# A change to a kernel

A Trainium2 kernel in raw Bass. Each change is traced through the code before it is run; then its result is given, and at the end why.

## The inputs

From the reference program:

~~~python
kernel_name = 'mk_xattn_ffn_d1_seqx_r4_d457e2'
~~~

The reference program's inputs, by name, type and shape:

~~~text
x: float32 [4, 512, 512]
ctx_1024: float32 [4, 512, 256]
L0_xattn_Wq: float32 [128, 256]
L0_xattn_bq: float32 [128]
L0_xattn_Wk: float32 [128, 256]
L0_xattn_bk: float32 [128]
L0_ffn_gate_w: float32 [8, 512]
L0_ffn_w_gate: float32 [8, 512, 352]
L0_ffn_w_up: float32 [8, 512, 352]
L0_ffn_w_down: float32 [8, 352, 512]
L0_ffn_sw_gate: float32 [512, 1408]
L0_ffn_sw_up: float32 [512, 1408]
L0_ffn_sw_down: float32 [1408, 512]
L0_ffn_shared_gate_w: float32 [512, 1]
~~~

## The kernel

This version passes the check below. Parts that the changes do not touch are left out, as marked.

~~~python
from contextlib import ExitStack
import concourse.bass as bass
from concourse import mybir
ALU = mybir.AluOpType
ACT = mybir.ActivationFunctionType
AX = mybir.AxisListType
F32 = mybir.dt.float32
F16 = mybir.dt.float16
BF16 = mybir.dt.bfloat16
P = 128
HI, LO = 0, 1
PAIRS = ((HI, HI), (HI, LO), (LO, HI))
# ... lines 13 to 26 stand in the diff
    (4, "gate"): [("x", 1)],
    (4, "up"): [("x", 2)],
    (4, "down"): [("x", 3)],
    (5, "gate"): [("attn", 0)],
    (5, "up"): [("attn", 1)],
    (5, "down"): [("attn", 2)],
    (6, "gate"): [("attn", 3)],
    (6, "up"): [("mix", 0)],
    (6, "down"): [("mix", 1)],
    (7, "gate"): [("mix", 2)],
    (7, "up"): [("mix", 3)],
    (7, "down"): [("stats2", 0)],
    (8, "start"): [("norm2", 0)],
    (8, "up"): [("h", 0)],
    (8, "down"): [("h", 1)],
    (9, "gate"): [("h", 2)],
# ... lines 43 to 49 stand in the diff
def build_xattn_moe(nc, x, ctx_in, w_q, b_q, w_k, b_k, gate_w, w_gate, w_up, w_down,
                    sw_gate, sw_up, sw_down, shared_gate_w, out, combine_dram):
    B, S, H = x.shape
    C = ctx_in.shape[2]
    E, _, I = w_gate.shape
    IS = sw_gate.shape[1]
    D = w_q.shape[0]
    RT = S // P
    KC = H // P
    CC = C // P
    EG = IS // I
    NG = E // EG + 1
    UT = IS // P
    NL = E + 1
    NC = NG * EG
    assert D == P and S == H and EG * I == IS and UT * P == IS and E % EG == 0
    EPS = 1e-5
    ATT_SCALE = 1024.0
    TURNS = CC + 3 * KC
    pieces = []
    for j in range(UT):
# ... lines 71 to 82 left out
    with ExitStack() as stack:
        def sb(name, shape, dt):
            return stack.enter_context(nc.sbuf_tensor(name, shape, dt))
        def sem(name):
            return stack.enter_context(nc.semaphore(name))
        bank = [stack.enter_context(nc.psum_tensor(f"bank{i}", [P, 512], F32)) for i in range(8)]
        gate_ps, up_ps, out_ps = bank[2], bank[3], bank[4:8]
        def att_bank(b, stage, i):
            if isinstance(b, int) and b == 0:
                first = {"ctx": 0, "qk": 2, "energy": 4, "x": 0, "attn": 4, "mix": 0, "h": 4, "logits": 0, "combine": 1}
                return bank[first[stage] + i]
            return bank[1] if stage == "combine" else bank[i % 2]
        rows = sb("rows", [P, B * RT * H], F32)
        hT = sb("hT", [P, 2, KC, B * S], F16)
        weights = sb("weights", [P, UT, 2, 3, 512], BF16)
        staging = sb("staging", [P, 2, 3, 512], F32)
        ctx_sb = sb("ctx_sb", [P, RT, C], F32)
        normed = sb("normed", [P, RT, H], F32)
        xnT = sb("xnT", [P, 2, KC, S], F16)
        expo = sb("expo", [P, RT, S], F32)
        combineT = sb("combineT", [NC, S], F32)
        attn_space = sb("attn_space", [P, 2 * RT * S], F16)
        attnT = attn_space[:, :].rearrange("p (a t n) -> p a t n", a=2, t=RT)
# ... lines 106 to 113 left out
        wqk = sb("wqk", [P, 2, C], F32)
        wqkT = sb("wqkT", [P, 2, CC, P], F32)
        bqk = sb("bqk", [P, 2], F32)
        gw_rows = combineT[0:NL, :]
        gw_rest = sb("gw_rest", [P, 2, KC, NL], F32)
        gw3 = sb("gw3", [P, KC, 3, NL], BF16)
        ident = sb("ident", [P, P], F32)
        before = sb("before", [P, E, E], F32)
        minus_half = sb("minus_half", [P, RT], F32)
        stats = sb("stats", [P, 2, RT, 6], F32)
# ... lines 124 to 127 left out
        exp_sum = sb("exp_sum", [P, RT], F32)
        sum_scaled = sb("sum_scaled", [P, RT], F32)
        inv_sum = sb("inv_sum", [P, RT], F32)
        logits = sb("logits", [P, RT, NL], F32)
        top = sb("top", [P, RT], F32)
        exp_in = sb("exp_in", [P, RT, NL], F32)
        exp_out = sb("exp_out", [P, RT, NL], F32)
        soft_sum = sb("soft_sum", [P, RT], F32)
        soft_inv = sb("soft_inv", [P, RT], F32)
        probs = sb("probs", [P, RT, E], F32)
        compared = wqk[:, :, :].rearrange("p a (t e j) -> p a t e j", t=RT, e=E)
        greater, equal = compared[:, 0], compared[:, 1]
        rank = sb("rank", [P, RT, E], F32)
        top_sum = sb("top_sum", [P, RT], F32)
        top_inv = sb("top_inv", [P, RT], F32)
        gate_den = sb("gate_den", [P, RT], F32)
        gate_val = sb("gate_val", [P, RT], F32)
        combine = sb("combine", [P, RT, NC], F32)
# ... lines 146 to 152 stand in the diff
        consts_zeroed, consts_ready = sem("consts_zeroed"), sem("consts_ready")
        wqk_turned, wqkT_ready = sem("wqk_turned"), sem("wqkT_ready")
        gw_turned, gw_step = sem("gw_turned"), sem("gw_step")
        stats_done, aggr_done = [sem("stats_done1"), sem("stats_done2")], [sem("aggr_done1"), sem("aggr_done2")]
        var_ready, rstd_ready = [sem("var_ready1"), sem("var_ready2")], [sem("rstd_ready1"), sem("rstd_ready2")]
        normed_ready = [sem("normed_ready1"), sem("normed_ready2")]
        turned = sem("turned")
        ctxT_ready, qk_done, qk_ready = sem("ctxT_ready"), sem("qk_done"), sem("qk_ready")
        xhi_ready, xlo_ready = sem("xhi_ready"), sem("xlo_ready")
        energy_done, max_ready, exp_done = sem("energy_done"), sem("max_ready"), sem("exp_done")
        sum_ready, inv_ready = sem("sum_ready"), sem("inv_ready")
        attn_ready = sem("attn_ready")
        ahi_ready, alo_ready = sem("ahi_ready"), sem("alo_ready")
        mix_done, added = sem("mix_done"), sem("added")
        hhi_ready, hlo_ready = sem("hhi_ready"), sem("hlo_ready")
        logits_done, logits_read = sem("logits_done"), sem("logits_read")
        r_step, exp_in_ready, r_exp = sem("r_step"), sem("exp_in_ready"), sem("r_exp")
        combine_ready, combine_turned, combineT_ready = sem("combine_ready"), sem("combine_turned"), sem("combineT_ready")
        high_split, split = sem("high_split"), sem("split")
# ... lines 172 to 178 stand in the diff
        def turn_count(b, stage):
            return b * TURNS + {"ctx": 0, "x": CC, "attn": CC + KC, "h": CC + 2 * KC}[stage]
        block = stack.enter_context(nc.Block())
        @block.sync
        def _(sp):
            rows_t = rows[:, :].rearrange("p (t h) -> p t h", h=H)
# ... lines 185 to 198 stand in the diff
                    sp.wait_ge(split, n - 1)
                slot = n % 2
                if g < NG - 1:
                    for kind, w in ((GATE, w_gate), (UP, w_up)):
                        dst = staging[:, slot, kind, :].rearrange("p (k u) -> p k u", k=KC)
                        for p0, p1, e in pieces[j]:
                            u0 = j * P + p0 - e * I
                            src = w[g * EG + e, :, u0:u0 + p1 - p0].rearrange("(k p) u -> p k u", p=P)
                            sp.dma_start(dst[:, :, p0:p1], src).then_inc(staged[slot], 16)
                    src = w_down.rearrange("e i h -> (e i) h")[(g * UT + j) * P:(g * UT + j + 1) * P, :]
                else:
                    for kind, w in ((GATE, sw_gate), (UP, sw_up)):
                        sp.dma_start(staging[:, slot, kind, :].rearrange("p (k u) -> p k u", k=KC),
                                     w[:, j * P:(j + 1) * P].rearrange("(k p) u -> p k u", p=P)
                                     ).then_inc(staged[slot], 16)
                    src = sw_down[j * P:(j + 1) * P, :]
                sp.dma_start(staging[:, slot, DOWN, :], src).then_inc(staged[slot], 16)
            def load_group(g):
                for j in range(UT):
                    load_unit_tile(g, j)
            def share_combine(b):
                sp.wait_ge(combineT_ready, b + 1)
                sp.dma_start(combine_dram[:, b * S:(b + 1) * S], combineT[:, :]).then_inc(combine_stored, 16)
                sp.wait_ge(combine_stored, 16 * (b + 1))
            def load_combine(g, t):
                n = g * B + t
                if n:
# ... lines 226 to 232 stand in the diff
            for j in range(EARLY, UT):
                load_unit_tile(0, j)
            for t in range(1, B):
# ... lines 236 to 249 stand in the diff
            nc.gpsimd.memset(before[:, :, :], 1.0).then_inc(consts_zeroed, 1)
            nc.gpsimd.memset(minus_half[:, :], -0.5).then_inc(consts_ready, 1)
            pool.wait_ge(consts_zeroed, 2)
            nc.gpsimd.affine_select(out=ident[:, :], in_=ident[:, :], compare_op=ALU.not_equal, fill=1.0,
                                    base=0, pattern=[[-1, P]], channel_multiplier=1).then_inc(consts_ready, 1)
            nc.gpsimd.affine_select(out=before[:, :, :], in_=before[:, :, :], compare_op=ALU.is_gt, fill=0.0,
                                    base=0, pattern=[[1, E], [-1, E]], channel_multiplier=0).then_inc(consts_ready, 1)
            arrived = [0, 0]
            def split_unit_tile(g, j):
                slot = (g * UT + j) % 2
                n_dmas = 3 if g == NG - 1 else 1 + 2 * len(pieces[j])
# ... lines 261 to 267 stand in the diff
                                        ALU.subtract).then_inc(split, 1)
            def inverse_deviation(which, b):
                pool.wait_ge(var_ready[which], b + 1)
                nc.gpsimd.tensor_tensor(rstd[:, which, :], var_eps[:, which, :], minus_half[:, :],
# ... lines 272 to 281 stand in the diff
                split_unit_tile(0, j)
            inverse_deviation(1, 1)
            for b in range(2, B):
                inverse_deviation(0, b)
                inverse_deviation(1, b)
            for g in range(1, NG):
                for j in range(UT):
                    split_unit_tile(g, j)
        @block.scalar
        def _(act):
            def load_context(b):
                src = ctx_in[0] if isinstance(b, int) else ctx_in[bass.ds(b, 1)].rearrange("b s c -> (b s) c")
                act.dma_start(ctx_sb[:, :, :], src.rearrange("(t p) c -> p t c", p=P)).then_inc(ctx_loaded, 16)
            def context_turned(b, c):
                act.wait_ge(turned, turn_count(b, "ctx") + c + 1)
                nc.scalar.copy(ctxT[:, c, :], att_bank(b, "ctx", c)[:, :]).then_inc(ctxT_ready, 1)
            def project(b, i):
                act.wait_ge(qk_done, 2 * b + i + 1)
                nc.scalar.activation((qT, kT)[i], att_bank(b, "qk", i)[:, :], ACT.Identity,
                                     bias=bqk[:, i:i + 1]).then_inc(qk_ready, 1)
            def exponential(b, n):
                act.wait_ge(max_ready, RT * b + n + 1)
                nc.scalar.activation(expo[:, n, :], att_bank(b, "energy", n)[:, :], ACT.Exp,
                                     bias=neg_max[:, n:n + 1],
                                     accum_out=exp_sum[:, n:n + 1]).then_inc(exp_done, 1)
            def x_high(b, c):
                act.wait_ge(turned, turn_count(b, "x") + c + 1)
                nc.scalar.copy(xnT[:, HI, c, :], att_bank(b, "x", c)[:, :]).then_inc(xhi_ready, 1)
            def attn_high(b, c):
                act.wait_ge(turned, turn_count(b, "attn") + c + 1)
                nc.scalar.copy(attnT[:, HI, c, :], att_bank(b, "attn", c)[:, :]).then_inc(ahi_ready, 1)
            def h_high(b, c):
                act.wait_ge(turned, turn_count(b, "h") + c + 1)
                nc.scalar.copy(hT[:, HI, c, bass.ds(b * S, S)], att_bank(b, "h", c)[:, :]).then_inc(hhi_ready, 1)
            def router_exp(b):
                act.wait_ge(exp_in_ready, b + 1)
                nc.scalar.activation(exp_out[:, :, :], exp_in[:, :, :], ACT.Exp).then_inc(r_exp, 1)
            load_context(0)
# ... lines 320 to 328 stand in the diff
                exponential(0, n)
            for c in range(KC):
                x_high(0, c)
            for c in range(KC):
                attn_high(0, c)
            for c in range(KC):
                h_high(0, c)
            router_exp(0)
            def attention(j, point, b):
                for stage, i in AT_POINT.get((j, point), ()):
                    if stage == "load":
                        load_context(b)
                    elif stage == "ctx":
                        context_turned(b, i)
                    elif stage == "qk":
                        project(b, i)
                    elif stage == "energy":
                        exponential(b, i)
                    elif stage == "x":
                        x_high(b, i)
                    elif stage == "attn":
                        attn_high(b, i)
                    elif stage == "h":
                        h_high(b, i)
                    elif stage == "logits":
                        router_exp(b)
            def ffn_block(n, b=None):
                def beside(j, point):
                    if b is not None:
                        attention(j, point, b)
                for j in range(UT):
                    beside(j, "start")
                    act.wait_ge(gate_done, n * UT + j + 1)
                    act.wait_ge(prod_ready, n * UT + PRIME + j)
                    nc.scalar.activation(silu_sb[:, :], gate_ps[:, :], ACT.Silu).then_inc(silu_ready, 1)
# ... lines 364 to 370 stand in the diff
                ffn_block(t, t + 1)
            with act.Fori(B - 1, NG * B) as n:
                ffn_block(n)
        @block.vector
        def _(dve):
            def statistics(which, b):
                if which == 1:
                    dve.wait_ge(added, RT * b + RT)
                    nc.vector.memset(carrier[:, 1:2], 0.0)
# ... lines 380 to 385 stand in the diff
                    op = nc.vector.bn_aggr(mean_var[:, which, i, :], stats[:, which, i, :])
                op.then_inc(aggr_done[which], 1)
                dve.wait_ge(aggr_done[which], b + 1)
                nc.vector.tensor_scalar(var_eps[:, which, :], mean_var[:, which, :, 1], EPS, None,
                                        ALU.add).then_inc(var_ready[which], 1)
            def normalize(which, b):
                dve.wait_ge(rstd_ready[which], b + 1)
# ... lines 393 to 399 stand in the diff
                                        ALU.subtract).then_inc(xlo_ready, 1)
            def row_max(b, n):
# ... lines 402 to 417 stand in the diff
                                        ALU.subtract).then_inc(alo_ready, 1)
            def add_mix(b, i):
                dve.wait_ge(mix_done, RT * b + i + 1)
                nc.vector.scalar_tensor_tensor(out=row_tile(b, i), in0=att_bank(b, "mix", i)[:, :],
                                               scalar=1.0 / ATT_SCALE, in1=row_tile(b, i),
                                               op0=ALU.mult, op1=ALU.add).then_inc(added, 1)
            def h_low(b, c):
                dve.wait_ge(hhi_ready, KC * b + c + 1)
                cols = bass.ds(b * S, S)
                nc.vector.tensor_tensor(hT[:, LO, c, cols], att_bank(b, "h", c)[:, :], hT[:, HI, c, cols],
                                        ALU.subtract).then_inc(hlo_ready, 1)
            def step(op, b, k):
                op.then_inc(r_step, 1)
                dve.wait_ge(r_step, ROUTE_STEPS * b + k)
            def over_tile(a):
                return a[:, :].unsqueeze(2).broadcast_to([P, RT, E])
            def read_logits(b):
                dve.wait_ge(logits_done, b + 1)
                parts = att_bank(b, "logits", 0)[:, 0:RT * 3 * NL].rearrange("p (t a e) -> p t e a", t=RT, a=3)
                nc.vector.tensor_reduce(logits[:, :, :], parts, AX.X, ALU.add).then_inc(logits_read, 1)
                dve.wait_ge(logits_read, b + 1)
                step(nc.vector.tensor_reduce(top[:, :], logits[:, :, 0:E], AX.X, ALU.max), b, 1)
                nc.vector.tensor_scalar(exp_in[:, :, E], logits[:, :, E], -1.0, None, ALU.mult)
                nc.vector.tensor_tensor(exp_in[:, :, 0:E], logits[:, :, 0:E], over_tile(top),
                                        ALU.subtract).then_inc(exp_in_ready, 1)
            def route(b):
                dve.wait_ge(r_exp, b + 1)
                nc.vector.tensor_scalar(gate_den[:, :], exp_out[:, :, E], 1.0, None, ALU.add)
                step(nc.vector.tensor_reduce(soft_sum[:, :], exp_out[:, :, 0:E], AX.X, ALU.add), b, 2)
                nc.vector.reciprocal(gate_val[:, :], gate_den[:, :])
                step(nc.vector.reciprocal(soft_inv[:, :], soft_sum[:, :]), b, 3)
# ... lines 449 to 460 stand in the diff
                                             .broadcast_to([P, RT, E * E]), ALU.mult), b, 6)
                step(nc.vector.tensor_tensor(greater.rearrange("p t e j -> p (t e j)"),
                                             greater.rearrange("p t e j -> p (t e j)"),
                                             equal.rearrange("p t e j -> p (t e j)"), ALU.add), b, 7)
                step(nc.vector.tensor_reduce(rank[:, :, :], greater, AX.X, ALU.add), b, 8)
                step(nc.vector.scalar_tensor_tensor(out=rank[:, :, :], in0=rank[:, :, :], scalar=TOP_K - 0.5,
                                                    in1=probs[:, :, :], op0=ALU.is_lt, op1=ALU.mult), b, 9)
                step(nc.vector.tensor_reduce(top_sum[:, :], rank[:, :, :], AX.X, ALU.add), b, 10)
                step(nc.vector.reciprocal(top_inv[:, :], top_sum[:, :]), b, 11)
                nc.vector.tensor_tensor(combine[:, :, 0:E], rank[:, :, :], over_tile(top_inv),
# ... lines 471 to 478 stand in the diff
            dve.sem_inc(down_done, PRIME)
            dve.sem_inc(block_summed, PRIME)
            dve.wait_ge(x0_loaded, 16)
            statistics(0, 0)
            normalize(0, 0)
            gw_ps = bank[3][:, 0:KC * NL].rearrange("p (k e) -> p k e", k=KC)
# ... lines 485 to 489 left out
            nc.vector.tensor_copy(gw3[:, :, 1, :], gw_rest[:, 0, :, :]).then_inc(gw_step, 1)
            dve.wait_ge(gw_step, 3)
            nc.vector.tensor_tensor(gw_rest[:, 1, :, :], gw_rest[:, 0, :, :], gw3[:, :, 1, :],
                                    ALU.subtract).then_inc(gw_step, 1)
            dve.wait_ge(gw_step, 4)
# ... lines 495 to 515 stand in the diff
                    if stage == "stats1":
                        statistics(0, b)
                    elif stage == "norm1":
                        normalize(0, b)
# ... lines 520 to 526 stand in the diff
                        attn_low(b, i)
                    elif stage == "mix":
                        add_mix(b, i)
                    elif stage == "stats2":
                        statistics(1, b)
                    elif stage == "norm2":
                        normalize(1, b)
                    elif stage == "h":
                        h_low(b, i)
                    elif stage == "logits":
# ... lines 537 to 544 stand in the diff
                        attention(j, point, b)
                for j in range(UT):
                    beside(j, "start")
                    beside(j, "gate")
                    dve.wait_ge(up_done, n * UT + j + 1)
                    dve.wait_ge(silu_ready, n * UT + PRIME + j + 1)
                    if j > 0:
                        dve.wait_ge(hid_lo, n * UT + j)
# ... lines 553 to 558 stand in the diff
                            op = nc.vector.tensor_tensor(prod[a:z, :], prod[a:z, :], combine_b[a:z, e, :], ALU.mult)
                    op.then_inc(scaled, 1)
                    beside(j, "up")
                    dve.wait_ge(hid_hi, n * UT + j + 1)
# ... lines 563 to 574 stand in the diff
        def _(pe):
            def turn_context(b, c):
                if c == 0:
                    pe.wait_ge(ctx_loaded, 16 * b + 16)
                if not isinstance(b, int):
                    pe.wait_ge((logits_read, combineT_ready)[c], b)
                for i in range(RT):
                    op = nc.tensor.transpose(att_bank(b, "ctx", c)[:, i * P:(i + 1) * P],
                                             ctx_sb[:, i, c * P:(c + 1) * P], ident[:, :])
                op.then_inc(turned, 1)
            def project(b, i):
                pe.wait_ge(ctxT_ready, CC * b + CC)
                for c in range(CC):
                    op = nc.tensor.matmul(att_bank(b, "qk", i)[:, :], wqkT[:, i, c, :], ctxT[:, c, :],
                                          start=(c == 0), stop=(c == CC - 1))
                op.then_inc(qk_done, 1)
            def energy(b, n):
                if n == 0:
                    pe.wait_ge(qk_ready, 2 * b + 2)
                elif n >= 2 and not isinstance(b, int):
                    pe.wait_ge(exp_done, RT * b + n - 1)
                nc.tensor.matmul(att_bank(b, "energy", n)[:, :], qT[:, n * P:(n + 1) * P], kT,
# ... lines 597 to 603 stand in the diff
                    else:
                        pe.wait_ge(xlo_ready, KC * b + c - 1)
                for i in range(RT):
                    op = nc.tensor.transpose(att_bank(b, "x", c)[:, i * P:(i + 1) * P],
                                             normed[:, i, c * P:(c + 1) * P], ident[:, :])
# ... lines 609 to 615 stand in the diff
                    else:
                        pe.wait_ge(alo_ready, KC * b + c - 1)
                for m in range(RT):
# ... lines 619 to 624 stand in the diff
                    pe.wait_ge(alo_ready, RT * b + RT)
# ... lines 626 to 639 stand in the diff
                    op = nc.tensor.transpose(att_bank(b, "h", c)[:, i * P:(i + 1) * P],
                                             normed[:, i, c * P:(c + 1) * P], ident[:, :])
                op.then_inc(turned, 1)
            def router_logits(b):
                pe.wait_ge(hlo_ready, KC * b + KC)
                for i in range(RT):
                    for c in range(KC):
                        for part in (HI, LO):
                            op = nc.tensor.matmul(att_bank(b, "logits", 0)[:, i * 3 * NL:(i + 1) * 3 * NL],
                                                  hT[:, part, c, bass.ds(b * S + i * P, P)],
                                                  gw3[:, c, :, :].rearrange("p a e -> p (a e)"),
                                                  start=(c == 0 and part == HI), stop=(c == KC - 1 and part == LO))
                op.then_inc(logits_done, 1)
            def turn_combine(b):
                pe.wait_ge(combine_ready, b + 1)
                for i in range(RT):
                    op = nc.tensor.transpose(att_bank(b, "combine", 0)[0:NC, i * P:(i + 1) * P],
# ... lines 657 to 663 stand in the diff
                                             wqk[:, i, c * P:(c + 1) * P], ident[:, :])
            op.then_inc(wqk_turned, 1)
            for c in range(CC):
                turn_context(0, c)
            pe.wait_ge(gw_loaded, 32)
            for c in range(KC):
                op = nc.tensor.transpose(bank[3][:, c * NL:(c + 1) * NL], gw_rows[:, c * P:(c + 1) * P],
                                         ident[0:NL, 0:NL])
            op.then_inc(gw_turned, 1)
            pe.wait_ge(wqkT_ready, 1)
            project(0, 0)
            pe.wait_ge(gw_step, 5)
            project(0, 1)
            for n in range(RT):
                energy(0, n)
            for c in range(KC):
# ... lines 680 to 691 stand in the diff
                        turn_context(b, i)
                    elif stage == "qk":
                        project(b, i)
                    elif stage == "energy":
                        energy(b, i)
                    elif stage == "x":
                        turn_x(b, i)
                    elif stage == "attn":
                        turn_attn(b, i)
                    elif stage == "mix":
                        mix(b, i)
                    elif stage == "h":
# ... lines 704 to 711 stand in the diff
                        for s, (wp, hp) in enumerate(PAIRS):
                            op = nc.tensor.matmul(ps[:, :], weights[:, j, wp, kind, c * P:(c + 1) * P],
                                                  hT[:, hp, c, bass.ds(t * S, S)], start=(c == 0 and s == 0),
                                                  stop=(c == KC - 1 and s == len(PAIRS) - 1))
                    return op
# ... lines 717 to 729 stand in the diff
                for j in range(UT):
                    pe.wait_ge(split, g * UT + j + 1)
                    pe.wait_ge(silu_ready, n * UT + PRIME + j)
                    product(GATE, j, gate_ps).then_inc(gate_done, 1)
# ... lines 734 to 739 stand in the diff
                    beside(j, "down")
                for j in range(UT - 2, UT):
# ... lines 742 to 747 stand in the diff
        "L0_ffn_w_gate", "L0_ffn_w_up", "L0_ffn_w_down", "L0_ffn_sw_gate", "L0_ffn_sw_up", "L0_ffn_sw_down",
        "L0_ffn_shared_gate_w"]
# ... lines 750 to 765 left out
~~~

## The check

Each version is built for the chip and then run in the instruction-level simulator with its race detector on. The run must end, and the outputs must be finite and agree with the reference within bounds. A version can fail by a data race, a semaphore race, a deadlock, NaN or inf, wrong values, a read of memory that it has not written, or a refusal by the build. The simulator fills memory that was never written with NaN and refuses most reads of bytes that still belong to an earlier tile.

## Change 1, to the kernel above

~~~diff
--- before.py
+++ after.py
@@ -13,14 +13,14 @@
 TOP_K = 2
 EARLY = 5
 AT_POINT = {
-    (0, "start"): [("load", 0), ("stats1", 0)],
+    (0, "start"): [("load", 0)],
     (0, "up"): [("ctx", 0)],
+    (0, "down"): [("stats1", 0)],
     (1, "gate"): [("ctx", 1)],
     (1, "up"): [("qk", 0)],
-    (1, "down"): [("norm1", 0)],
     (2, "gate"): [("qk", 1)],
     (2, "up"): [("energy", 0)],
-    (2, "down"): [("energy", 1)],
+    (2, "down"): [("energy", 1), ("norm1", 0)],
     (3, "gate"): [("energy", 2)],
     (3, "up"): [("energy", 3)],
     (3, "down"): [("x", 0), ("scale", 0)],
@@ -43,7 +43,6 @@
     (9, "up"): [("h", 3)],
     (9, "down"): [("logits", 0)],
     (10, "gate"): [("route", 0)],
-    (10, "down"): [("combine", 0)],
 }
 ROUTE_STEPS = 11
 GATE, UP, DOWN = 0, 1, 2
@@ -146,7 +145,7 @@
         carrier = sb("carrier", [P, 2], F32)
         x0_loaded, x_rest_loaded = sem("x0_loaded"), sem("x_rest_loaded")
         ctx_loaded = sem("ctx_loaded")
-        wqk_loaded, gw_loaded = sem("wqk_loaded"), sem("gw_loaded")
+        wqk_loaded, bqk_loaded, gw_loaded = sem("wqk_loaded"), sem("bqk_loaded"), sem("gw_loaded")
         staged = [sem("staged0"), sem("staged1")]
         combine_stored = sem("combine_stored")
         combine_loaded, out_stored = sem("combine_loaded"), sem("out_stored")
@@ -172,7 +171,7 @@
         gate_done, up_done, down_done = sem("gate_done"), sem("up_done"), sem("down_done")
         silu_ready, prod_ready = sem("silu_ready"), sem("prod_ready")
         scaled, hid_hi, hid_lo = sem("scaled"), sem("hid_hi"), sem("hid_lo")
-        block_summed = sem("block_summed")
+        out_done, block_summed = sem("out_done"), sem("block_summed")
         PRIME = 1
         def row_tile(b, i):
             return rows[:, bass.ds((b * RT + i) * H, H)]
@@ -185,14 +184,6 @@
             def load_rows(b0, b1, x_sem):
                 sp.dma_start(rows_t[:, b0 * RT:b1 * RT, :],
                              x[b0:b1].rearrange("b (t p) h -> p (b t) h", p=P)).then_inc(x_sem, 16)
-            load_rows(0, 1, x0_loaded)
-            sp.dma_start(wqk[:, 0, :], w_q).then_inc(wqk_loaded, 16)
-            sp.dma_start(wqk[:, 1, :], w_k).then_inc(wqk_loaded, 16)
-            sp.dma_start(bqk[:, 0:1], b_q.rearrange("(p a) -> p a", a=1)).then_inc(wqk_loaded, 16)
-            sp.dma_start(bqk[:, 1:2], b_k.rearrange("(p a) -> p a", a=1)).then_inc(wqk_loaded, 16)
-            sp.dma_start(gw_rows[0:E, :], gate_w).then_inc(gw_loaded, 16)
-            sp.dma_start(gw_rows[E:NL, :], shared_gate_w.rearrange("h a -> a h")).then_inc(gw_loaded, 16)
-            load_rows(1, B, x_rest_loaded)
             def load_unit_tile(g, j):
                 n = g * UT + j
                 if n >= 2:
@@ -226,7 +217,17 @@
                     sp.wait_ge(scaled, UT * n)
                 src = combine_dram[g * EG:(g + 1) * EG, t * S:(t + 1) * S]
                 sp.dma_start(combine_b[:, :, :], src.partition_broadcast(P)).then_inc(combine_loaded, 16)
-            for j in range(EARLY):
+            sp.dma_start(wqk[:, 0, :], w_q).then_inc(wqk_loaded, 16)
+            sp.dma_start(wqk[:, 1, :], w_k).then_inc(wqk_loaded, 16)
+            load_rows(0, 1, x0_loaded)
+            sp.dma_start(bqk[:, 0:1], b_q.rearrange("(p a) -> p a", a=1)).then_inc(bqk_loaded, 16)
+            sp.dma_start(bqk[:, 1:2], b_k.rearrange("(p a) -> p a", a=1)).then_inc(bqk_loaded, 16)
+            sp.dma_start(gw_rows[0:E, :], gate_w).then_inc(gw_loaded, 16)
+            sp.dma_start(gw_rows[E:NL, :], shared_gate_w.rearrange("h a -> a h")).then_inc(gw_loaded, 16)
+            load_unit_tile(0, 0)
+            load_unit_tile(0, 1)
+            load_rows(1, B, x_rest_loaded)
+            for j in range(2, EARLY):
                 load_unit_tile(0, j)
             share_combine(0)
             load_combine(0, 0)
@@ -236,14 +237,18 @@
                 share_combine(t)
                 load_combine(0, t)
             for g in range(1, NG):
-                load_group(g)
-                for t in range(B):
+                for j in range(UT - 2):
+                    load_unit_tile(g, j)
+                load_combine(g, 0)
+                for j in range(UT - 2, UT):
+                    load_unit_tile(g, j)
+                for t in range(1, B):
                     load_combine(g, t)
             for t in range(B):
-                sp.wait_ge(block_summed, PRIME + B * (NG - 1) + t + 1)
-                sp.dma_start(out[t].rearrange("(t p) h -> p t h", p=P),
-                             rows_t[:, t * RT:(t + 1) * RT, :]).then_inc(out_stored, 16)
-            sp.wait_ge(out_stored, 16 * B)
+                for i in range(RT):
+                    sp.wait_ge(block_summed, PRIME + RT * (B * (NG - 1) + t) + i + 1)
+                    sp.dma_start(out[t, i * P:(i + 1) * P, :], row_tile(t, i)).then_inc(out_stored, 16)
+            sp.wait_ge(out_stored, 16 * B * RT)
         @block.gpsimd
         def _(pool):
             nc.gpsimd.memset(ident[:, :], 0.0).then_inc(consts_zeroed, 1)
@@ -261,7 +266,10 @@
                 arrived[slot] += 16 * n_dmas
                 pool.wait_ge(staged[slot], arrived[slot])
                 if g > 0:
-                    pool.wait_ge(down_done, PRIME + UT * (B * g - 1) + j + 1)
+                    if j < UT - 1:
+                        pool.wait_ge(down_done, PRIME + (UT - 1) * (B * g - 1) + j + 1)
+                    else:
+                        pool.wait_ge(block_summed, PRIME + RT * B * g)
                 nc.gpsimd.tensor_copy(weights[:, j, HI, :, :], staging[:, slot, :, :]).then_inc(high_split, 1)
                 pool.wait_ge(high_split, g * UT + j + 1)
                 nc.gpsimd.tensor_tensor(weights[:, j, LO, :, :], staging[:, slot, :, :], weights[:, j, HI, :, :],
@@ -272,10 +280,10 @@
                                         ALU.pow).then_inc(rstd_ready[which], 1)
             pool.wait_ge(consts_ready, 3)
             inverse_deviation(0, 0)
-            for j in range(0, 2):
+            for j in range(0, 3):
                 split_unit_tile(0, j)
             inverse_deviation(1, 0)
-            for j in range(2, EARLY):
+            for j in range(3, EARLY):
                 split_unit_tile(0, j)
             inverse_deviation(0, 1)
             for j in range(EARLY, UT):
@@ -320,9 +328,9 @@
             act.wait_ge(wqk_turned, 1)
             nc.scalar.copy(wqkT[:, :, :, :].rearrange("p a c d -> p (a c d)"),
                            bank[2][:, :]).then_inc(wqkT_ready, 1)
-            act.wait_ge(wqk_loaded, 64)
             for c in range(CC):
                 context_turned(0, c)
+            act.wait_ge(bqk_loaded, 32)
             for i in range(2):
                 project(0, i)
             for n in range(RT):
@@ -364,7 +372,7 @@
                     beside(j, "gate")
                     beside(j, "up")
                     act.wait_ge(scaled, n * UT + j + 1)
-                    act.wait_ge(down_done, n * UT + PRIME + max(0, j - 2))
+                    act.wait_ge(down_done, n * (UT - 1) + PRIME + max(0, j - 2))
                     nc.scalar.copy(hidden[:, j % 3, HI, :], prod[:, :]).then_inc(hid_hi, 1)
                     beside(j, "down")
             with act.Fori(0, B - 1) as t:
@@ -380,6 +388,8 @@
                 for i in range(RT):
                     op = nc.vector.bn_stats(stats[:, which, i, :], row_tile(b, i))
                 op.then_inc(stats_done[which], 1)
+                variance(which, b)
+            def variance(which, b):
                 dve.wait_ge(stats_done[which], b + 1)
                 nc.vector.memset(carrier[:, 0:1], 0.0)
                 for i in range(RT):
@@ -393,7 +403,7 @@
                 for i in range(RT):
                     op = nc.vector.tensor_scalar(normed[:, i, :], row_tile(b, i), mean_var[:, which, i, 0:1],
                                                  rstd[:, which, i:i + 1], ALU.subtract, ALU.mult)
-                op.then_inc(normed_ready[which], 1)
+                    op.then_inc(normed_ready[which], 1)
             def x_low(b, c):
                 dve.wait_ge(xhi_ready, KC * b + c + 1)
                 nc.vector.tensor_tensor(xnT[:, LO, c, :], att_bank(b, "x", c)[:, :], xnT[:, HI, c, :],
@@ -402,16 +412,16 @@
                 dve.wait_ge(energy_done, RT * b + n + 1)
                 nc.vector.tensor_reduce(neg_max[:, n:n + 1], att_bank(b, "energy", n)[:, :], AX.X, ALU.max,
                                         negate=True).then_inc(max_ready, 1)
-            def scale_attn(b):
-                dve.wait_ge(exp_done, RT * b + RT)
-                nc.vector.tensor_scalar(sum_scaled[:, :], exp_sum[:, :], 1.0 / ATT_SCALE, None,
+            def scale_attn(b, n):
+                one = slice(n, n + 1)
+                dve.wait_ge(exp_done, RT * b + n + 1)
+                nc.vector.tensor_scalar(sum_scaled[:, one], exp_sum[:, one], 1.0 / ATT_SCALE, None,
                                         ALU.mult).then_inc(sum_ready, 1)
-                dve.wait_ge(sum_ready, b + 1)
-                nc.vector.reciprocal(inv_sum[:, :], sum_scaled[:, :]).then_inc(inv_ready, 1)
-                dve.wait_ge(inv_ready, b + 1)
-                for n in range(RT):
-                    op = nc.vector.tensor_scalar(expo[:, n, :], expo[:, n, :], inv_sum[:, n:n + 1], None, ALU.mult)
-                op.then_inc(attn_ready, 1)
+                dve.wait_ge(sum_ready, RT * b + n + 1)
+                nc.vector.reciprocal(inv_sum[:, one], sum_scaled[:, one]).then_inc(inv_ready, 1)
+                dve.wait_ge(inv_ready, RT * b + n + 1)
+                nc.vector.tensor_scalar(expo[:, n, :], expo[:, n, :], inv_sum[:, one], None,
+                                        ALU.mult).then_inc(attn_ready, 1)
             def attn_low(b, c):
                 dve.wait_ge(ahi_ready, KC * b + c + 1)
                 nc.vector.tensor_tensor(attnT[:, LO, c, :], att_bank(b, "attn", c)[:, :], attnT[:, HI, c, :],
@@ -449,12 +459,10 @@
                 nc.vector.tensor_copy(combine[:, :, E:NC],
                                       gate_val[:, :].unsqueeze(2).broadcast_to([P, RT, NC - E]))
                 step(nc.vector.tensor_tensor(probs[:, :, :], exp_out[:, :, 0:E], over_tile(soft_inv), ALU.mult), b, 4)
-                for i in range(RT):
-                    p_other = probs[:, i, :].unsqueeze(1).broadcast_to([P, E, E])
-                    p_own = probs[:, i, :].unsqueeze(2).broadcast_to([P, E, E])
-                    nc.vector.tensor_tensor(greater[:, i, :, :], p_other, p_own, ALU.is_gt)
-                    op = nc.vector.tensor_tensor(equal[:, i, :, :], p_other, p_own, ALU.is_equal)
-                step(op, b, 5)
+                p_other = probs[:, :, :].unsqueeze(2).broadcast_to([P, RT, E, E])
+                p_own = probs[:, :, :].unsqueeze(3).broadcast_to([P, RT, E, E])
+                nc.vector.tensor_tensor(greater, p_other, p_own, ALU.is_gt)
+                step(nc.vector.tensor_tensor(equal, p_other, p_own, ALU.is_equal), b, 5)
                 step(nc.vector.tensor_tensor(equal.rearrange("p t e j -> p t (e j)"),
                                              equal.rearrange("p t e j -> p t (e j)"),
                                              before[:, :, :].rearrange("p e j -> p (e j)").unsqueeze(1)
@@ -471,8 +479,6 @@
                                         ALU.mult).then_inc(combine_ready, 1)
             def combine_out(b):
                 dve.wait_ge(combine_turned, b + 1)
-                if not isinstance(b, int):
-                    dve.wait_ge(combine_stored, 16 * b)
                 nc.vector.tensor_copy(combineT[:, :], att_bank(b, "combine", 0)[0:NC, :]).then_inc(combineT_ready, 1)
             dve.sem_inc(silu_ready, PRIME)
             dve.sem_inc(prod_ready, PRIME)
@@ -495,21 +501,24 @@
             nc.vector.tensor_copy(gw3[:, :, 2, :], gw_rest[:, 1, :, :]).then_inc(gw_step, 1)
             for n in range(RT):
                 row_max(0, n)
-            scale_attn(0)
+                if n > 0:
+                    scale_attn(0, n - 1)
+            scale_attn(0, RT - 1)
             for c in range(KC):
                 x_low(0, c)
-            for c in range(KC):
                 attn_low(0, c)
             for i in range(RT):
                 add_mix(0, i)
-            statistics(1, 0)
+                dve.wait_ge(added, i + 1)
+                op = nc.vector.bn_stats(stats[:, 1, i, :], row_tile(0, i))
+            op.then_inc(stats_done[1], 1)
+            variance(1, 0)
             normalize(1, 0)
             for c in range(KC):
                 h_low(0, c)
             dve.wait_ge(consts_ready, 3)
             read_logits(0)
             route(0)
-            combine_out(0)
             dve.wait_ge(x_rest_loaded, 16)
             def attention(j, point, b):
                 for stage, i in AT_POINT.get((j, point), ()):
@@ -520,7 +529,8 @@
                     elif stage == "energy":
                         row_max(b, i)
                     elif stage == "scale":
-                        scale_attn(b)
+                        for n in range(RT):
+                            scale_attn(b, n)
                     elif stage == "x":
                         x_low(b, i)
                     elif stage == "attn":
@@ -537,8 +547,6 @@
                         read_logits(b)
                     elif stage == "route":
                         route(b)
-                    elif stage == "combine":
-                        combine_out(b)
             def ffn_block(n, t, b=None):
                 def beside(j, point):
                     if b is not None:
@@ -553,6 +561,8 @@
                     nc.vector.tensor_tensor(prod[:, :], silu_sb[:, :], up_ps[:, :], ALU.mult).then_inc(prod_ready, 1)
                     dve.wait_ge(prod_ready, n * UT + PRIME + j + 1)
                     if j == 0:
+                        if b is not None:
+                            combine_out(b - 1)
                         dve.wait_ge(combine_loaded, n * 16 + 16)
                     for p0, p1, e in pieces[j]:
                         for a, z in legal(p0, p1):
@@ -563,12 +573,13 @@
                     nc.vector.tensor_tensor(hidden[:, j % 3, LO, :], prod[:, :], hidden[:, j % 3, HI, :],
                                             ALU.subtract).then_inc(hid_lo, 1)
                     beside(j, "down")
-                dve.wait_ge(down_done, n * UT + PRIME + UT)
-                for i in range(RT):
-                    op = nc.vector.tensor_tensor(row_tile(t, i), out_ps[i][:, :], row_tile(t, i), ALU.add)
-                op.then_inc(block_summed, 1)
+                for i in range(RT):
+                    dve.wait_ge(out_done, n * RT + i + 1)
+                    nc.vector.tensor_tensor(row_tile(t, i), out_ps[i][:, :], row_tile(t, i),
+                                            ALU.add).then_inc(block_summed, 1)
             with dve.Fori(0, B - 1) as t:
                 ffn_block(t, t, t + 1)
+            combine_out(B - 1)
             with dve.Fori(B - 1, NG * B) as n:
                 ffn_block(n, n % B)
         @block.tensor
@@ -597,7 +608,7 @@
                                  start=True, stop=True).then_inc(energy_done, 1)
             def turn_x(b, c):
                 if c == 0:
-                    pe.wait_ge(normed_ready[0], b + 1)
+                    pe.wait_ge(normed_ready[0], RT * b + RT)
                 if not isinstance(b, int):
                     if c < 2:
                         pe.wait_ge(exp_done, RT * b + c + 3)
@@ -609,7 +620,7 @@
                 op.then_inc(turned, 1)
             def turn_attn(b, c):
                 if c == 0:
-                    pe.wait_ge(attn_ready, b + 1)
+                    pe.wait_ge(attn_ready, RT * b + RT)
                 if not isinstance(b, int):
                     if c < 2:
                         pe.wait_ge(xlo_ready, KC * b + c + 3)
@@ -619,6 +630,12 @@
                     op = nc.tensor.transpose(att_bank(b, "attn", c)[:, m * P:(m + 1) * P],
                                              expo[:, m, c * P:(c + 1) * P], ident[:, :])
                 op.then_inc(turned, 1)
+            def mix_chunk(b, i, c):
+                for s, (xp, ap) in enumerate(PAIRS):
+                    op = nc.tensor.matmul(att_bank(b, "mix", i)[:, :], xnT[:, xp, c, i * P:(i + 1) * P],
+                                          attnT[:, ap, c, :], start=(c == 0 and s == 0),
+                                          stop=(c == KC - 1 and s == len(PAIRS) - 1))
+                return op
             def mix(b, i):
                 if i == 0:
                     pe.wait_ge(xlo_ready, KC * b + KC)
@@ -626,14 +643,11 @@
                 elif i >= 2 and not isinstance(b, int):
                     pe.wait_ge(added, RT * b + i - 1)
                 for c in range(KC):
-                    for s, (xp, ap) in enumerate(PAIRS):
-                        op = nc.tensor.matmul(att_bank(b, "mix", i)[:, :], xnT[:, xp, c, i * P:(i + 1) * P],
-                                              attnT[:, ap, c, :], start=(c == 0 and s == 0),
-                                              stop=(c == KC - 1 and s == len(PAIRS) - 1))
+                    op = mix_chunk(b, i, c)
                 op.then_inc(mix_done, 1)
             def turn_h(b, c):
                 if c == 0:
-                    pe.wait_ge(normed_ready[1], b + 1)
+                    pe.wait_ge(normed_ready[1], RT * b + RT)
                 elif c >= 2 and not isinstance(b, int):
                     pe.wait_ge(hlo_ready, KC * b + c - 1)
                 for i in range(RT):
@@ -657,7 +671,7 @@
                                              combine[:, i, :], ident[:, :])
                 op.then_inc(combine_turned, 1)
             pe.wait_ge(consts_ready, 3)
-            pe.wait_ge(wqk_loaded, 64)
+            pe.wait_ge(wqk_loaded, 32)
             for i in range(2):
                 for c in range(CC):
                     op = nc.tensor.transpose(bank[2][:, (i * CC + c) * P:(i * CC + c + 1) * P],
@@ -680,12 +694,24 @@
                 turn_x(0, c)
             for c in range(KC):
                 turn_attn(0, c)
+            for c in range(KC // 2):
+                pe.wait_ge(xlo_ready, c + 1)
+                pe.wait_ge(alo_ready, c + 1)
+                for i in range(RT):
+                    mix_chunk(0, i, c)
+            pe.wait_ge(alo_ready, KC)
             for i in range(RT):
-                mix(0, i)
-            for c in range(KC):
-                turn_h(0, c)
+                for c in range(KC // 2, KC):
+                    op = mix_chunk(0, i, c)
+                op.then_inc(mix_done, 1)
+            for i in range(RT):
+                pe.wait_ge(normed_ready[1], i + 1)
+                for c in range(KC):
+                    op = nc.tensor.transpose(att_bank(0, "h", c)[:, i * P:(i + 1) * P],
+                                             normed[:, i, c * P:(c + 1) * P], ident[:, :])
+                    if i == RT - 1:
+                        op.then_inc(turned, 1)
             router_logits(0)
-            turn_combine(0)
             def attention(j, point, b):
                 for stage, i in AT_POINT.get((j, point), ()):
                     if stage == "ctx":
@@ -704,8 +730,6 @@
                         turn_h(b, i)
                     elif stage == "logits":
                         router_logits(b)
-                    elif stage == "combine":
-                        turn_combine(b)
             def ffn_block(n, g, t, b=None):
                 def product(kind, j, ps):
                     for c in range(KC):
@@ -717,13 +741,16 @@
                 def down(j):
                     pe.wait_ge(hid_lo, n * UT + j + 1)
                     if j == 0:
-                        pe.wait_ge(block_summed, n + PRIME)
+                        pe.wait_ge(block_summed, n * RT + PRIME)
                     for i in range(RT):
                         for s, (hp, wp) in enumerate(PAIRS):
                             op = nc.tensor.matmul(out_ps[i][:, :], hidden[:, j % 3, hp, i * P:(i + 1) * P],
                                                   weights[:, j, wp, DOWN, :], start=(j == 0 and s == 0),
                                                   stop=(j == UT - 1 and s == len(PAIRS) - 1))
-                    op.then_inc(down_done, 1)
+                        if j == UT - 1:
+                            op.then_inc(out_done, 1)
+                    if j < UT - 1:
+                        op.then_inc(down_done, 1)
                 def beside(j, point):
                     if b is not None:
                         attention(j, point, b)
@@ -734,6 +761,8 @@
                     beside(j, "gate")
                     pe.wait_ge(prod_ready, n * UT + PRIME + j)
                     product(UP, j, up_ps).then_inc(up_done, 1)
+                    if j == 0 and b is not None:
+                        turn_combine(b - 1)
                     beside(j, "up")
                     if j >= 2:
                         down(j - 2)
@@ -742,6 +771,7 @@
                     down(j)
             with pe.Fori(0, B - 1) as t:
                 ffn_block(t, 0, t, t + 1)
+            turn_combine(B - 1)
             with pe.Fori(B - 1, NG * B) as n:
                 ffn_block(n, n // B, n % B)
 _INS = ["x", "ctx_1024", "L0_xattn_Wq", "L0_xattn_bq", "L0_xattn_Wk", "L0_xattn_bk", "L0_ffn_gate_w",
~~~

### Trace

1. Hunks in order.
 - AT_POINT: stats1 moves to (0,"down"), norm1 to (2,"down"), and combine leaves the table.
 - New semaphores `bqk_loaded` and `out_done`.
 - SP: start loads are reordered, the first combine load comes earlier in each later group, and the output is stored per row tile.
 - Pool: `split_unit_tile` waits on a rescaled `down_done` or on `block_summed`; split order becomes 0..2, then 3..4.
 - ACT: `bqk_loaded` wait; hidden's `down_done` count uses UT-1 per block.
 - DVE: `variance` split out, `normed_ready` per tile, `scale_attn` per tile, 4-D compares, `combine_out` moved and its `combine_stored` wait removed, prologue order of x_low/attn_low/statistics changed, block sums per bank.
 - PE: counts of `normed_ready` and `attn_ready`, `mix_chunk`, prologue mix reordered over banks, prologue h turns by row, `wqk_loaded` 32, `turn_combine` moved, `out_done`.

2. Start loads. `wqk_loaded` receives two DMAs, 32 in all, and PE waits for 32. `bqk_loaded` receives 32, and ACT waits for 32 before `project(0, i)` reads `bqk`. Each threshold is the full count of its DMAs. `x_rest_loaded` is still waited on before the loop.

3. Could SP and Pool now block each other at the start? Unit n=4 needs split 3, and Pool splits units 0..2 before `inverse_deviation(1, 0)`. `share_combine(0)` needs `combine_out(0)` in block 0 at j=0, which needs split 1. Units 0..4 are issued before it. `inverse_deviation(0, 1)` needs stats1 at (0,"down"), which needs `combine_loaded` 16, and SP issues that load before unit 5. The chain advances.

4. Moved combine. Block t runs `turn_combine(t)` after the UP product of j=0, waiting `combine_ready` t+1 from `route(t)`, which is earlier on DVE. It writes bank[1]. `turn_context(b, 1)` later waits `combineT_ready` b = t+1, after the copy. Does the removed `combine_stored` wait expose combineT? In block t-1 DVE waited `combine_loaded` 16*t. SP issued that load after `sp.wait_ge(combine_stored, 16 * (b + 1))` with b=t-1, so the store had finished. `combine` itself is rewritten by route(t+1) only after `combine_turned` t+1. The last pair, with index B-1, sits after each first loop on both engines.

5. Block counters. Each block adds UT-1 to `down_done`, RT to `out_done` and RT to `block_summed`. Down(0) of block n waits n*RT+1, which is all earlier sums. Pool's j<UT-1 threshold is 1+(UT-1)*(B*g-1)+j+1, exactly down(j) of the previous group's last block; j=UT-1 waits 1+RT*B*g. Hidden's slot for down(UT-1) is no longer covered by ACT's `down_done` wait at the next block. ACT also waits `scaled` n*UT+j+1, and DVE signals that only after its `out_done` waits of block n-1. The final store's 1+RT*n+i+1 matches the sum of tile i.

6. SP in later groups: units 0..UT-3 need splits only up to UT-5 of that group. `load_combine(g, 0)` needs `scaled` UT*g*B from the previous block, and no later unit feeds that. No cycle appears.

7. Per-tile attention scale: `sum_ready`, `inv_ready` and `attn_ready` each advance RT per batch, with waits RT*b+n+1; PE waits RT*b+RT. The order row_max(0,n), scale(0,n-1) needs exp n-1, whose maximum has already been posted. The 4-D compares have RT, E, E as free dims, three per operand, matching `greater`'s view.

8. Prologue mix. Old `mix(0, 0)` began with `pe.wait_ge(xlo_ready, KC * b + KC)` and the alo wait, so all of the x tiles were consumed before any mix matmul. The new code is:
 `for c in range(KC // 2): pe.wait_ge(xlo_ready, c + 1); pe.wait_ge(alo_ready, c + 1); for i in range(RT): mix_chunk(0, i, c)`.
 Do all the banks it writes stand free at c=0? `att_bank` for b==0 has `"x": 0` and `"mix": 0`, returning `bank[first[stage] + i]`. So x tile c lives in bank[c] and mix tile i is written to bank[i]: the same banks 0..3.

9. First trip, c=0. With S == H, RT equals KC; the x stages use at least banks 0..3. PE waits for `xlo_ready` 1 and `alo_ready` 1, then issues mix_chunk(0,0,0) to bank[0], (0,1,0) to bank[1], (0,2,0) to bank[2], (0,3,0) to bank[3], each with start=True.
 DVE's order is x_low(0,0), attn_low(0,0), x_low(0,1), attn_low(0,1), and so on. `alo_ready` becomes 1 when attn_low(0,0) finishes. x_low(0,1), which reads `att_bank(b, "x", c)` = bank[1], comes after that increment. x_low(0,2) and x_low(0,3) read bank[2] and bank[3] later still.

10. Does anything else hold PE back? Earlier PE waits in the prologue are on `normed_ready`, `attn_ready`, `ctxT_ready` and the like; none follows x_low(0,1). `mix_chunk` itself contains no wait. `turn_attn(0, c)` with integer b skips its `xlo_ready` and `alo_ready` waits. Nor does DVE wait for PE here: `x_low` waits only on `xhi_ready`. So x_low(0,1..3) and the matmuls into bank[1..3] are unordered: a TensorE write against a VectorE read of the same bytes.
 The Trainium skill's PSUM page says engines must be kept apart by bank and quadrant, and that a TensorE write meeting a VectorE read there raises a collision. If PE goes first, x_low would also subtract from mix sums instead of x, so xnT's LO part would be wrong.

11. Second half of that code: `alo_ready` KC follows x_low(0,3) on DVE's FIFO, so the chunks c=2,3 find xnT complete. That wait comes after the first-half matmuls and cannot protect their banks.

12. Prologue h: banks 4..7 were attn's, read before `alo_ready` KC. Each c is signalled on its last row in order, so the `turned` counts hold. bn_stats of tile i follows `dve.wait_ge(added, i + 1)`. No second fault here.

13. Weighing: the counters, the moved combine and the loads close. The unordered access in step 9 exists on every schedule, in batch 0, before any block runs. The forecast is a data race on PSUM bank[1] (then 2 and 3) between the first mix chunk and `x_low(0, 1)`. Wrong values could follow, but the race detector should meet the conflict first.

Verdict before the run: it fails with a data race (chance of passing: 3 in 100).

### Result

The version failed with a data race.

~~~text
PsumBankConflict: PSUM bank conflict (core 0): PE WRITE(bank1) and the earlier DVE READ(bank1) both use PSUM bank 1, partitions 0-31, and nothing orders them: the earlier instruction is DVE instruction #38 and engine PE is only synchronized with DVE instructions through #37.
Prior Instruction I-925 : DVE TensorTensor wait:S[xhi_ready]>=2 out=[dt.float16@xnT_set+2560:[[4096, 128], [1, 512]]] in=[dt.float32@bank1_set:[[512, 128], [1, 512]], dt.float16@xnT_set+512:[[4096, 128], [1, 512]]] op=AluOpType.subtract  update:S[xlo_ready]++1
Current Instruction I-1681 :  PE Matmult out=[dt.float32@bank1_set:[[512, 128], [1, 512]]] in=[dt.float16@attn_space_set:[[4096, 128], [1, 512]], dt.float16@xnT_set+128:[[4096, 128], [1, 128]]] start_tensor_calc=True stop_tensor_calc=False tile_size=(128, 128) tile_position=(0, 0) 
~~~

## Trying a fix

Step 9 found it: I-925, waiting `xhi_ready>=2`, is `x_low(0, 1)` reading bank 1; I-1681, reading `xnT_set+128`, is `mix_chunk(0, 1, 0)`. PE's waits reach DVE #37, not #38. All four `x_low` reads must precede the first chunk, which one `xlo_ready` wait for KC supplies.

~~~diff
--- before.py
+++ after.py
@@ -695,6 +695,6 @@
             for c in range(KC):
                 turn_attn(0, c)
+            pe.wait_ge(xlo_ready, KC)
             for c in range(KC // 2):
-                pe.wait_ge(xlo_ready, c + 1)
                 pe.wait_ge(alo_ready, c + 1)
                 for i in range(RT):
~~~

`xlo_ready` reaches KC only after `x_low(0, 3)`, so banks 0 to 3 are free before any chunk. `attn_low(0, 3)` may still overlap the first-half chunks. No cycle forms: all `turn_x` and `turn_attn` calls are already issued, and DVE needs nothing from the mix to get there. The risk left is a fault hidden behind this one, in the moved combine or the rescaled counters; their arithmetic closes. Chance of passing: 88 in 100.

The patched version passed the check.

The pass confirms that waiting for `xlo_ready` KC before the first mix trip orders PE behind all four x reads; the patched version was not run on a chip. The patch cures the fault. It gives up the overlap of that trip with the later `x_low` calls and with `attn_low(0, 1)` and `attn_low(0, 2)`. The rule itself asks less than that all four reads precede the first chunk: `mix_chunk(0, i, 0)` writes bank[i] alone, so a wait for `xlo_ready` i + 1 ahead of each of these chunks would order the same accesses, untested here. Running every `x_low` before the first `attn_low` on DVE would be another place to mend, untested here.

## Why change 1 failed

The rule that decides the case is to keep engines apart by PSUM bank and quadrant, as the Trainium skill's PSUM page has it. Before the change, `mix(0, 0)` waited for `xlo_ready` KC ahead of its first matmul, which protected all four banks. By that page a chip raises a collision, and the read mostly gets wrong data, when the two accesses overlap in time; not run on a chip.

The trace in hindsight. The forecast was right. Steps 8 to 10 decided it and hold. The result settles step 10's question whether anything else held PE back: nothing did. The relocated combine, the rescaled counters and the per-tile waits of steps 2 to 7 and 12 are also in the patched version, so they pass the simulator there. Wrong values from PE going first, in step 10, were not seen: the check stopped at the conflict.

To carry over. When an accumulation loop is turned inside out so that one step writes several PSUM banks, check that, ahead of the first write to each bank, a wait covers the last access to that bank by another engine, and not only the producer of the chunk consumed.
